# A change to a kernel

A Trainium2 kernel in raw Bass. Each change is traced through the code before it is run; then its result is given, and at the end why.

## The inputs

From the reference program:

~~~python
kernel_name = 'mk_adj_preln_d2_adj_r2_16781a'
_drawn_inputs = setup_inputs
def setup_inputs(seed: int=0):
    np.random.seed(seed)
    _w = jnp.asarray
    def _rec_inputs():
        import jax
        import jax.numpy as jnp
        _gk = jax.random.key(seed)
        x = -0.0002928 + 1 * jax.random.normal(jax.random.fold_in(_gk, 1), (4096, 256), jnp.float32)
        _a = jax.random.bernoulli(jax.random.fold_in(_gk, 2), 0.000976562, (4096, 4096))
        _af = _a.astype(jnp.float32)
        adj = _af
        return (x, adj)
    x, adj = _rec_inputs()
    def _L0_gnn_setup():
        import jax, jax.numpy as jnp
        import numpy as np
        N = 4096
        D_IN = 256
        D_OUT = 256
        NEG_BIG = -9000000000000000.0
        key = jax.random.key(seed)
        kx, ka, kw, kb, kn, ke = jax.random.split(key, 6)
        x = jax.random.normal(kx, (N, D_IN), dtype=jnp.float32)
        adj = (jax.random.uniform(ka, (N, N)) > 0.9).astype(jnp.float32)
        stdv = 1.0 / np.sqrt(D_OUT)
        weight = jax.random.uniform(kw, (D_IN, D_OUT), minval=-stdv, maxval=stdv, dtype=jnp.float32)
        bias = jax.random.uniform(kb, (D_OUT,), minval=-stdv, maxval=stdv, dtype=jnp.float32)
        node_w = jax.random.uniform(kn, (D_IN, 1), minval=-1.0, maxval=1.0, dtype=jnp.float32)
        stdv_e = 1.0 / np.sqrt(D_IN)
        edge_w = jax.random.uniform(ke, (D_IN, D_IN), minval=-stdv_e, maxval=stdv_e, dtype=jnp.float32)
        return {'x': x, 'adj': adj, 'weight': weight, 'bias': bias, 'node_w': node_w, 'edge_w': edge_w}
    _L0_gnn_all = _L0_gnn_setup()
    _L0_gnn_in = {k: v for k, v in _L0_gnn_all.items() if k in ('weight', 'bias', 'node_w', 'edge_w')}
    del _L0_gnn_all
    def _L1_gnn_setup():
        import jax, jax.numpy as jnp
        import numpy as np
        N = 4096
        DIN = 256
        DOUT = 256
        key = jax.random.key(seed)
        k1, k2, k3 = jax.random.split(key, 3)
        H_in = jax.random.normal(k1, (N, DIN), dtype=jnp.float32)
        u = jax.random.uniform(k2, (N, N), dtype=jnp.float32)
        upper = (u < 0.005).astype(jnp.float32)
        upper = jnp.triu(upper, k=1)
        A = upper + upper.T
        limit = np.sqrt(6.0 / (DIN + DOUT)).astype(np.float32)
        W = jax.random.uniform(k3, (DIN, DOUT), dtype=jnp.float32, minval=-limit, maxval=limit)
        return {'H_in': H_in, 'A': A, 'W': W}
    _L1_gnn_all = _L1_gnn_setup()
    _L1_gnn_in = {k: v for k, v in _L1_gnn_all.items() if k in ('W',)}
    del _L1_gnn_all
    return {'x': x, 'adj': adj, 'L0_gnn_weight': _L0_gnn_in['weight'], 'L0_gnn_bias': _L0_gnn_in['bias'], 'L0_gnn_node_w': _L0_gnn_in['node_w'], 'L0_gnn_edge_w': _L0_gnn_in['edge_w'], 'L1_gnn_W': _L1_gnn_in['W']}
def setup_inputs(seed=0):
    import zlib
    import numpy as np
    out = dict(_drawn_inputs(seed))
    spreads = {}
    factors = {'L0_gnn_weight': 8.0, 'L0_gnn_node_w': 8.0, 'L0_gnn_edge_w': 8.0}
    for name, (base, spread) in spreads.items():
        noise = np.random.default_rng([zlib.crc32(name.encode()), seed]).standard_normal(out[name].shape)
        drawn = base * np.exp(spread * noise) if base else spread * noise
        out[name] = jnp.asarray(drawn.astype(out[name].dtype))
    for name, factor in factors.items():
        out[name] = (out[name] * factor).astype(out[name].dtype)
    return out
~~~

## The kernel

This version passes the check below. Parts that the changes do not touch are left out, as marked.

~~~python
from contextlib import ExitStack
import concourse.bass as bass
from concourse import mybir
F32 = mybir.dt.float32
BF16 = mybir.dt.bfloat16
I32 = mybir.dt.int32
U32 = mybir.dt.uint32
ALU = mybir.AluOpType
ACT = mybir.ActivationFunctionType
AX = mybir.AxisListType
P = 128
N = 4096
D = 256
T = N // P
KC = D // P
SC = 512
NS = N // SC
NEG_BIG = -9000000000000000.0
EPS = 1e-5
RMAX = bass.bass_isa.ReduceOp.max
BLK = 256
NBLK = N // BLK
KD = 5
TOP = 16
L = TOP + 4 + 2
LO = L - KD
LC = L + LO + 1
NOWHERE = 1.0e15
BATCH = 2
NB = T // BATCH
LB = 16
CH = KD + 1
SLOTS = 6
RING = 6
LEAD = 3
ABUF = 3
GRP = 8
GROUPS = [(0, 8), (8, 16), (16, 24), (24, 30), (30, 32)]
GW = D + 1
EARLY = 8
PER_I = 6
ZTURN = 4
class Signal:
    def __init__(self, sem, per=1):
        self.sem, self.per = sem, per
    def by(self, ins):
        return ins.then_inc(self.sem, 1)
    def wait(self, eng, t, k=None):
        eng.wait_ge(self.sem, t * self.per + (self.per if k is None else k))
def edge_path(nc, flag, x, adj, w0, bias, node_w, edge_w, w1, out, table0, table1):
# ... lines 51 to 56 left out
    with ctx:
        def sb(name, shape, dt=F32):
            return ctx.enter_context(nc.sbuf_tensor(name, shape, dt))
        def bank(name):
            return ctx.enter_context(nc.psum_tensor(name, [P, SC], F32))
        def sem(name):
            return ctx.enter_context(nc.semaphore(name))
        def sig(name, per=1):
            return Signal(sem(name), per)
        X = sb("X", [P, T, D])
        G = sb("G", [P, T, GW])
        A = sb("A", [P, ABUF, N])
        AH = A[:].bitcast(BF16).rearrange("p b (n two) -> p b n two", two=2)[:, :, :, 1]
        HJ = sb("HJ", [P, SLOTS, CH, D])
        W = sb("W", [P, T, TOP + 8])
        VAL = sb("VAL", [P, T, L])
        PEN = sb("PEN", [P, T, L])
        DEG = sb("DEG", [P, T])
        CUM = sb("CUM", [P, LB, LO])
        HALF = sb("HALF", [P, T])
        NEGC = sb("NEGC", [P, T])
        NBR = sb("NBR", [P, T, CH], U32)
        ROW = sb("ROW", [P, T])
        SQ = sb("SQ", [P, T, 2])
        NATT = sb("NATT", [P, T])
        MV = sb("MV", [P, T, 2])
        VE = sb("VE", [P, GRP, 2])
# ... lines 84 to 86 left out
        RSTD = sb("RSTD", [P, T])
        NEGM = sb("NEGM", [P, T])
        DINV = sb("DINV", [P, T])
        MZ = sb("MZ", [P, KC, GW])
        EW = sb("EW", [P, KC, D])
        EWT = sb("EWT", [P, KC, D])
        W0 = sb("W0", [P, KC, D])
        W1 = sb("W1", [P, KC, D])
        BIAS = sb("BIAS", [P, D])
# ... lines 96 to 104 left out
        POW = sb("POW", [P, NBLK, P], BF16)
        C2 = sb("C2", [P, 2, BLK])
        PT = sb("PT", [P, BATCH, TOP + 2], U32)
        RES = sb("RES", [P, BATCH, TOP])
        EI = sb("EI", [P, BATCH, L], U32)
        WI = sb("WI", [P, BATCH, L], I32)
        WN = sb("WN", [P, BATCH, L], I32)
        DV = sb("DV", [P, BATCH, KD])
        PLC = sb("PLC", [P, BATCH, LO])
        LST = sb("LST", [P, LB, LC])
        DIST = sb("DIST", [P, 2, P])
        R = sb("R", [P, RING, P])
        RT = sb("RT", [P, RING, P])
        MAT = sb("MAT", [P, RING, LO])
# ... lines 119 to 121 left out
        SD = sb("SD", [P, RING, KD])
        SO = sb("SO", [P, 2])
        SM = sb("SM", [P, 2, LO])
        SR = sb("SR", [P, 2, L + 1])
        MS = sb("MS", [P, 2])
        EX = sb("EX", [P, 2, L + 1])
# ... lines 128 to 130 left out
        WE = sb("WE", [P, 2])
        DG = sb("DG", [P, 2, CH, P])
        ZT = sb("ZT", [P, 2, KC, P])
        st = sb("st", [P, 2, 6])
        HT = DG[:].rearrange("p s c n -> p (s c n)")[:, 0:4 * KC * P].rearrange("p (s c n) -> p s c n", s=4, c=KC)
        junk = sb("junk", [P, N // 2], BF16)
        YD, YS, Y2 = prod, C2, junk[:].bitcast(F32).rearrange("p (b d) -> p b d", b=4)[:, 0:2, :]
        OT = junk[:].bitcast(F32).rearrange("p (b d) -> p b d", b=4)[:, 2:4, :]
        zs = sb("zs", [P, 8])
        badm, badn = DIST[:, 0, 0:T], DIST[:, 1, 0:T]
        bC = [bank("code0"), bank("code1")]
        bL, bG, bB, bW, bZ, bO = (bank(n) for n in ("lists", "g_rows", "by_row", "at_edges", "z", "o"))
        PL = bL[:, 0:2 * LO + 1]
        BR = bB[:, 0:LO]
        WT = bW[:, 0:LO]
        PFX = bL[:, 256:256 + BATCH]
        ZROW, ZALL, ZSUM = bO[0:1, 0:P], bO[:, 264:265], bO[:, 272:273]
# ... lines 148 to 157 left out
        stored0 = [sem(f"table0_stored{i}") for i in range(T // GRP)]
        z_top, z_row, z_max, z_all, z_neg, z_exp, z_sum, z_inv, z_att = (sem(f"node_{n}") for n in ("row_max", "max_turned", "max", "max_spread", "max_negated", "exp", "sum", "inverse", "attention"))
        code, top8, cleared, found, checked = sig("coded"), sig("top8"), sig("top8_cleared"), sig("found"), sig("squares_summed", 2)
        dec = Signal(sem("decoded"), 12 + BATCH)
# ... lines 162 to 167 left out
        smask, smax, expd = sig("scores_masked", 2), sig("row_max"), sig("exponentials")
        inv, rscale = sig("row_inverse"), sig("row_scale")
        wt_ps, wedge, diag = sig("weights_at_edges"), sig("edge_weight"), sig("diagonals", CH)
        zt_ps, zt_sb, o_ps, x1, stat1, aggr1 = (sig(n) for n in ("z_product", "z_kept", "o_product", "x1", "stats1", "means1"))
        ve1, sq1, inv1, rd1, nm1 = (sig(n) for n in ("var1", "root1", "inverse1", "scale1", "negmean1"))
        h1 = sig("h1")
# ... lines 174 to 178 left out
        NGRP = T // GRP
        block = ctx.enter_context(nc.Block())
        def late(i):
            a = EARLY + PER_I * i
            return range(a, min(a + PER_I, T)) if i >= 0 else range(0)
# ... lines 184 to 193 left out
            def load(t):
                if t >= ABUF:
                    code.wait(sp, t - ABUF)
                    checked.wait(sp, t - ABUF)
                sp.dma_start(A[:, t % ABUF, :], adj_t[t]).then_inc(in_a[t % ABUF], 16)
# ... lines 199 to 216 left out
        def _(g):
# ... lines 218 to 225 left out
            def gather(t, table, sems):
                for c in range(CH):
                    g.indirect_dma_start(out=HJ[:, t % SLOTS, c, :], out_offset=None, in_=table,
                                         in_offset=bass.IndirectOffsetOnAxis(ap=NBR[:, t, c:c + 1], axis=0)).then_inc(sems[t % SLOTS], 16)
            for t in range(T):
# ... lines 231 to 233 left out
                gather(t, table0, gath)
            g.wait_ge(stored1, 16 * len(GROUPS))
            for t in range(T):
                if t < SLOTS:
# ... lines 238 to 245 left out
        def _(v):
            V = nc.vector
# ... lines 248 to 257 left out
            def v_stat(t):
                if t % GRP == 0:
                    v.wait_ge(in_x[t // GRP], 16)
                stat0.by(V.bn_stats(st[:, t % 2, :], X[:, t, :]))
                stat0.wait(v, t)
                aggr0.by(V.bn_aggr(MV[:, t, :], st[:, t % 2, :]))
            def roots0(i):
                gs = slice(i * GRP, (i + 1) * GRP)
                sq0.wait(v, i)
                rstd0.by(V.reciprocal(RSTD[:, gs], SQ0[:, i, :]))
                rstd0.wait(v, i)
                negm0.by(V.scalar_tensor_tensor(NEGM[:, gs], MV[:, gs, 0], -1.0, RSTD[:, gs], ALU.mult, ALU.mult))
            def keep_ht(t):
                turned0.wait(v, t)
                if t >= 4:
                    g_ps.wait(v, t - 4)
                ht0.by(V.tensor_copy(HT[:, t % 4].rearrange("p c n -> p (c n)"), bT[t % 2][:, 0:D]))
            def top(t):
                code.wait(v, t)
                top8.by(V.max(W[:, t, 0:8], bC[t % 2][:, 0:BLK]))
            def clear(t):
                top8.wait(v, t)
                cleared.by(V.match_replace(C2[:, t % 2, :], W[:, t, 0:8], bC[t % 2][:, 0:BLK], 0.0))
            def rest(t):
                cleared.wait(v, t)
                found.by(V.max(W[:, t, 8:16], C2[:, t % 2, :]))
            def decode(b):
                ts = slice(b * BATCH, (b + 1) * BATCH)
                ls = slice(b * BATCH % LB, b * BATCH % LB + BATCH)
                step = lambda k: dec.wait(v, b, k)
                WU = W[:, ts, :].bitcast(U32)
                found.wait(v, ts.stop - 1)
                dec.by(V.tensor_scalar(PT[:, :, 0:TOP], WU[:, :, 0:TOP], 0x7F800000, None, ALU.bitwise_and))
                step(1)
                dec.by(V.tensor_tensor(RES[:], W[:, ts, 0:TOP], PT[:, :, 0:TOP].bitcast(F32), ALU.subtract))
                step(2)
                for j in range(BATCH):
                    dec.by(V.max(W[:, b * BATCH + j, TOP:TOP + 8], RES[:, j, :]))
                step(2 + BATCH)
                dec.by(V.tensor_scalar(PT[:, :, TOP:], WU[:, :, TOP:TOP + 2], 0x7F800000, None, ALU.bitwise_and))
                step(3 + BATCH)
                dec.by(V.tensor_tensor(W[:, ts, TOP + 4:L], W[:, ts, TOP:TOP + 2], PT[:, :, TOP:].bitcast(F32), ALU.subtract))
                step(4 + BATCH)
                dec.by(V.tensor_copy(WI[:], W[:, ts, 0:L]))
                dec.by(V.tensor_scalar(EI[:], WU[:, :, 0:L], 15, 0xFF00, ALU.logical_shift_right, ALU.bitwise_and))
                dec.by(V.tensor_scalar(VAL[:, ts, :], W[:, ts, 0:L], float(BLK), None, ALU.is_ge))
                step(5 + BATCH)
                dec.by(V.tensor_scalar(WN[:], WI[:], BLK - 1, None, ALU.bitwise_and))
                step(7 + BATCH)
                dec.by(V.tensor_scalar(PEN[:, ts, :], VAL[:, ts, :], NEG_BIG, -NEG_BIG, ALU.mult, ALU.add))
                if b >= LB // BATCH:
                    listed.wait(v, (b - LB // BATCH + 1) * BATCH - 1)
                step(8 + BATCH)
                dec.by(V.scalar_tensor_tensor(LST[:, ls, 0:L], EI[:], -float(135 * BLK + N), WN[:], ALU.add, ALU.add))
                dec.by(V.reduce_sum(DEG[:, ts], VAL[:, ts, :], AX.X))
                for j in range(BATCH):
                    t = b * BATCH + j
                    ins = V.tensor_tensor_scan(CUM[:, t % LB, :], VAL[:, t, KD:L], VAL[:, t, KD:L], 0.0, ALU.add, ALU.bypass)
                ins.then_inc(count.sem, 1)
                step(10 + BATCH)
                dec.by(V.tensor_tensor(DV[:], LST[:, ls, 0:KD], VAL[:, ts, 0:KD], ALU.mult))
                count.wait(v, b)
                half.by(V.tensor_scalar(HALF[:, ts], CUM[:, ls, LO - 1], 0.5, -0.5, ALU.mult, ALU.add))
                step(12 + BATCH)
                nbrd.by(V.tensor_scalar(NBR[:, ts, 0:KD], DV[:], float(N), float(N), ALU.add, ALU.min))
            def positions(b):
                ts = slice(b * BATCH, (b + 1) * BATCH)
                ls = slice(b * BATCH % LB, b * BATCH % LB + BATCH)
                prefix.wait(v, b)
                place.by(V.tensor_tensor(PLC[:], CUM[:, ls, :], PFX.unsqueeze(2).broadcast_to([P, BATCH, LO]), ALU.add))
                half.wait(v, b)
                place.by(V.scalar_tensor_tensor(NEGC[:, ts], PFX, -1.0, HALF[:, ts], ALU.mult, ALU.subtract))
                place.wait(v, b, 1)
                place.by(V.tensor_tensor(LST[:, ls, L:L + LO], PLC[:], VAL[:, ts, KD:L], ALU.mult))
            def rows_matrix(t):
                dist.wait(v, t)
                if t >= RING:
                    wt_ps.wait(v, t - RING)
                rmat.by(V.tensor_scalar(R[:, t % RING, :], DIST[:, t % 2, :], HALF[:, t:t + 1], None, ALU.is_le))
            def matches(t):
                listed.wait(v, t)
                match.by(V.tensor_scalar(MAT[:, t % RING, :], PL[:, LO:2 * LO], par1[:], None, ALU.is_equal))
                row.by(V.tensor_copy(ROW[:, t:t + 1], PL[:, 2 * LO:]))
            def neighbours(t):
                match.wait(v, t)
                jr.by(V.tensor_tensor_reduce(out=tl[:], in0=PL[:, 0:LO], in1=MAT[:, t % RING, :], scale=1.0, scalar=0.0,
                                             op0=ALU.mult, op1=ALU.add, accum_out=js[:]))
            def last_neighbour(t):
                jr.wait(v, t)
                nbr.by(V.tensor_scalar(NBR[:, t, KD:CH], js[:], float(N), float(N), ALU.add, ALU.min))
            def edge_matrix(t, signal):
                row.wait(v, t)
                signal.by(V.tensor_scalar(RT[:, t % RING, :], col1[:], ROW[:, t:t + 1], None, ALU.is_equal))
            def direct_score(t, k):
                n = CH * t + k
                if k == 0:
                    v.wait_ge(gath[t % SLOTS], 16 * CH * (t // SLOTS + 1))
                    g_sb.wait(v, t)
                if n >= 2:
                    v.wait_ge(score.sem, n - 1)
                score.by(V.tensor_tensor_reduce(out=prod[:, n % 2], in0=G[:, t, 0:D], in1=HJ[:, t % SLOTS, k, :], scale=1.0, scalar=0.0,
                                                op0=ALU.mult, op1=ALU.add, accum_out=SD[:, t % RING, k:k + 1]))
            def edge_score(t):
                n = CH * t + KD
                gexp.wait(v, t)
                v.wait_ge(score.sem, n - 1)
                score.by(V.tensor_tensor_reduce(out=prod[:, n % 2], in0=bG[:, 0:D], in1=HJ[:, t % SLOTS, KD, :], scale=1.0, scalar=0.0,
                                                op0=ALU.mult, op1=ALU.add, accum_out=SO[:, t % 2:t % 2 + 1]))
            def place_score(t):
                score.wait(v, t)
                scm.by(V.tensor_scalar(SM[:, t % 2, :], MAT[:, t % RING, :], SO[:, t % 2:t % 2 + 1], None, ALU.mult))
            def mask(t):
                if t >= 2:
                    expd.wait(v, t - 2)
                smask.by(V.tensor_tensor(SR[:, t % 2, 0:KD], PEN[:, t, 0:KD], SD[:, t % RING, :], ALU.subtract))
                srow.wait(v, t)
                smask.by(V.tensor_tensor(SR[:, t % 2, KD:L], PEN[:, t, KD:L], BR, ALU.subtract))
            def row_max(t):
                smask.wait(v, t)
                smax.by(V.tensor_reduce(MS[:, t % 2:t % 2 + 1], SR[:, t % 2, :], AX.X, ALU.min))
            def diagonal(t, k):
                if k == 0:
                    expd.wait(v, t)
                    if t >= 2:
                        zt_ps.wait(v, t - 2)
                diag.by(V.tensor_scalar(DG[:, t % 2, k, :], ident[:], EX[:, t % 2, k:k + 1], None, ALU.mult))
            def edge_weight(t):
                wt_ps.wait(v, t)
                wedge.by(V.tensor_tensor_reduce(out=tl[:], in0=WT, in1=MAT[:, t % RING, :], scale=1.0, scalar=0.0,
                                                op0=ALU.mult, op1=ALU.add, accum_out=WE[:, t % 2:t % 2 + 1]))
            def weighted_matrix(t):
                wedge.wait(v, t)
                diag.by(V.tensor_scalar(DG[:, t % 2, KD, :], RT[:, t % RING, :], WE[:, t % 2:t % 2 + 1], None, ALU.mult))
            def inverse(t):
                expd.wait(v, t)
                inv.by(V.reciprocal(rs[:, t % 4:t % 4 + 1], es[:, t % 4:t % 4 + 1]))
            def row_scale(t):
                inv.wait(v, t)
                rscale.by(V.tensor_tensor(rsn[:, t % 2:t % 2 + 1], rs[:, t % 4:t % 4 + 1], NATT[:, t:t + 1], ALU.mult))
            def attended(t):
                o_ps.wait(v, t)
                rscale.wait(v, t)
                if t % GRP == 0:
                    xb.wait(v, t // GRP)
                x1.by(V.scalar_tensor_tensor(X[:, t, :], bO[:, 0:D], rsn[:, t % 2:t % 2 + 1], X[:, t, :], ALU.mult, ALU.add))
            def stats1(t):
                x1.wait(v, t)
                stat1.by(V.bn_stats(st[:, t % 2, :], X[:, t, :]))
            def means1(t):
                stat1.wait(v, t)
                aggr1.by(V.bn_aggr(MV[:, t, :], st[:, t % 2, :]))
            def norm_a(i):
                a, b = GROUPS[i]
                aggr1.wait(v, b - 1)
                V.tensor_scalar_add(VE[:, 0:b - a, 0], MV[:, a:b, 1], EPS)
                ve1.by(V.tensor_scalar_add(VE[:, 0:b - a, 1], DEG[:, a:b], 1.0))
            def norm_b(i):
                a, b = GROUPS[i]
                sq1.wait(v, i)
                inv1.by(V.reciprocal(RT2[:, 0:b - a], RT2[:, 0:b - a]))
                inv1.wait(v, i)
                V.tensor_copy(DINV[:, a:b], RT2[:, 0:b - a, 1])
                rd1.by(V.tensor_tensor(RSTD[:, a:b], RT2[:, 0:b - a, 0], RT2[:, 0:b - a, 1], ALU.mult))
                rd1.wait(v, i)
                nm1.by(V.scalar_tensor_tensor(NEGM[:, a:b], MV[:, a:b, 0], -1.0, RSTD[:, a:b], ALU.mult, ALU.mult))
            def variance0(i):
                aggr0.wait(v, (i + 1) * GRP - 1)
                ve0.by(V.tensor_scalar_add(VE0[:, i, :], MV[:, i * GRP:(i + 1) * GRP, 1], EPS))
            for i in range(NGRP):
                for t in range(i * GRP, (i + 1) * GRP):
                    v_stat(t)
                    if i >= 1 and t % GRP == 1:
                        roots0(i - 1)
                variance0(i)
                if i == 0:
                    v.wait_ge(m_ps, 1)
                    V.tensor_copy(MZ[:, :, 0:D], bO[:].rearrange("p (c n) -> p c n", c=KC)).then_inc(m_sb, 1)
                    for k in range(NBLK):
                        ins = V.tensor_scalar(POW[:, k, :], ident[:], float(BLK << k), None, ALU.mult)
                    ins.then_inc(c_dve, 1)
            roots0(NGRP - 1)
            for n in range(LEAD):
                top(n)
                clear(n)
                rest(n)
                if n == BATCH - 1:
                    decode(0)
                    keep_ht(0)
                    keep_ht(1)
                    positions(0)
            for t in range(2, EARLY):
                keep_ht(t)
            def add_bias(i):
                v.wait_ge(in_n, 32)
                h0.wait(v, (i + 1) * GRP - 1)
                xb.by(V.tensor_tensor(X[:, i * GRP:(i + 1) * GRP, :], X[:, i * GRP:(i + 1) * GRP, :],
                                      BIAS[:].unsqueeze(1).broadcast_to([P, GRP, D]), ALU.add))
            def node_max(i, k):
                if i == ZTURN and k == 0:
                    g_sb.wait(v, T - 1)
                    V.reduce_max(zs[:, 0:1], G[:, :, D], AX.X).then_inc(z_top, 1)
                if i == ZTURN and k == 1:
                    v.wait_ge(z_row, 1)
                    V.reduce_max(zs[0:1, 1:2], ZROW, AX.X).then_inc(z_max, 1)
                if i == ZTURN and k == 2:
                    v.wait_ge(z_all, 1)
                    V.tensor_scalar_mul(zs[:, 2:3], ZALL, -1.0).then_inc(z_neg, 1)
            def node_scale(i, k):
                if i == ZTURN + 1 and k == 0:
                    v.wait_ge(z_sum, 1)
                    V.reciprocal(zs[:, 5:6], ZSUM).then_inc(z_inv, 1)
                if i == ZTURN + 1 and k == 1:
                    v.wait_ge(z_inv, 1)
                    V.tensor_scalar_mul(NATT[:], NATT[:], zs[:, 5:6]).then_inc(z_att, 1)
                    v.wait_ge(z_att, 1)
            for i in range(T + 7):
                f, u, w, c, z = i + LEAD < T, i < T, 0 <= i - 3 < T, 0 <= i - 4 < T, 0 <= i - 6 < T
                if u:
                    rows_matrix(i)
                node_max(i, 0)
                if w:
                    direct_score(i - 3, 0)
                node_scale(i, 0)
                if w:
                    direct_score(i - 3, 1)
                if c:
                    mask(i - 4)
                if w:
                    direct_score(i - 3, 2)
                if c:
                    row_max(i - 4)
                node_max(i, 1)
                node_scale(i, 1)
                if w:
                    direct_score(i - 3, 3)
                if u:
                    matches(i)
                if w:
                    direct_score(i - 3, 4)
                if u:
                    neighbours(i)
                node_max(i, 2)
                if c:
                    diagonal(i - 4, 0)
                    diagonal(i - 4, 1)
                if u:
                    last_neighbour(i)
                    edge_matrix(i, rtm)
                if c:
                    for k in range(2, KD):
                        diagonal(i - 4, k)
                    edge_weight(i - 4)
                for t in late(i):
                    keep_ht(t)
                if i < NGRP:
                    add_bias(i)
                if f:
                    top(i + LEAD)
                if c:
                    weighted_matrix(i - 4)
                    inverse(i - 4)
                if f:
                    clear(i + LEAD)
                if w:
                    edge_score(i - 3)
                if z:
                    row_scale(i - 6)
                    attended(i - 6)
                if w:
                    place_score(i - 3)
                if f:
                    rest(i + LEAD)
                if z:
                    stats1(i - 6)
                for n, (_, b) in enumerate(GROUPS):
                    if b == i - 6:
                        norm_b(n)
                if f and (i + LEAD) % BATCH == BATCH - 1:
                    decode((i + LEAD) // BATCH)
                if z:
                    means1(i - 6)
                for n, (_, b) in enumerate(GROUPS):
                    if b == i - 5:
                        norm_a(n)
                if i % BATCH == BATCH - 1 and i + 1 < T:
                    positions((i + 1) // BATCH)
            checked.wait(v, T - 1)
            V.tensor_reduce(badn, SQ[:], AX.X, ALU.add).then_inc(end_d, 1)
            v.wait_ge(end_d, 1)
            V.tensor_tensor(badm, badn, DEG[:], ALU.not_equal).then_inc(end_d, 1)
            v.wait_ge(end_d, 2)
            V.tensor_tensor(badn, HALF[:], NEGC[:], ALU.subtract).then_inc(end_d, 1)
            v.wait_ge(end_d, 3)
            V.scalar_tensor_tensor(badn, badn, float(P - 1), badm, ALU.is_gt, ALU.max).then_inc(end_d, 1)
            v.wait_ge(end_d, 4)
            V.reduce_max(zs[:, 6:7], badn, AX.X).then_inc(end_d, 1)
            zt_ps.wait(v, T - 1)
            for t in range(T + 3):
                if t < T:
                    if t >= RING:
                        y_ps.wait(v, t - RING)
                    edge_matrix(t, rt1)
                    v.wait_ge(g1[t % SLOTS], 16 * CH * (t // SLOTS + 1))
                    if t >= 2:
                        yd.wait(v, t - 2)
                    ysum.by(V.tensor_reduce(YD[:, t % 2, :], HJ[:, t % SLOTS, 0:KD, :].rearrange("p k d -> p d k"), AX.X, ALU.add))
                if 0 <= t - 3 < T:
                    n = t - 3
                    o1_sb.wait(v, n)
                    if n >= 2:
                        v.wait_ge(stored[n % 2], 16 * (n // 2))
                    o_add.by(V.tensor_tensor(OT[:, n % 2, :], Y2[:, n % 2, :], X[:, n, :], ALU.add))
                if t < T:
                    ysum.wait(v, t)
                    y_ps.wait(v, t)
                    if t >= 2:
                        turned1.wait(v, t - 2)
                    yd.by(V.tensor_tensor(YS[:, t % 2, :], bY[t % 2][:, 0:D], YD[:, t % 2, :], ALU.add))
            v.wait_ge(end_p, 1)
            V.tensor_copy(flag[:], zs[:, 7:8]).then_inc(end_d, 1)
            v.wait_ge(end_d, 6)
        @block.scalar
        def _(a):
            S_ = nc.scalar
            def squares(t, j):
                if j == 0:
                    a.wait_ge(in_a[t % ABUF], 16 * (t // ABUF + 1))
                if 2 * t + j >= 1:
                    a.wait_ge(checked.sem, 2 * t + j)
                checked.by(S_.activation(junk[:], A[:, t % ABUF, j * (N // 2):(j + 1) * (N // 2)], ACT.Square, accum_out=SQ[:, t, j:j + 1]))
            def g_keep(t):
                g_ps.wait(a, t)
                a.wait_ge(stored0[t // GRP], 16)
                g_sb.by(S_.copy(G[:, t, :], bP[t % 2][:, 0:GW]))
            def distance(t):
                place.wait(a, t // BATCH, 2)
                if t >= 2:
                    rmat.wait(a, t - 2)
                dist.by(S_.activation(DIST[:, t % 2, :], epos[:], ACT.Abs, bias=NEGC[:, t:t + 1]))
            def exponent(t):
                smax.wait(a, t)
                if t >= 2:
                    inv.wait(a, t - 2)
                    diag.wait(a, t - 2)
                    wt_ps.wait(a, t - 2)
                expd.by(S_.activation(EX[:, t % 2, :], SR[:, t % 2, :], ACT.Exp, bias=MS[:, t % 2:t % 2 + 1], scale=-1.0, accum_out=es[:, t % 4:t % 4 + 1]))
            def keep_z(t):
                zt_ps.wait(a, t)
                if t >= 2:
                    o_ps.wait(a, t - 2)
                zt_sb.by(S_.copy(ZT[:, t % 2].rearrange("p c n -> p (c n)"), bZ[:, 0:D]))
            def next_h(t):
                for n, (b, _) in enumerate(GROUPS):
                    if b == t:
                        nm1.wait(a, n)
                h1.by(S_.activation(G[:, t, 0:D], X[:, t, :], ACT.Relu, bias=NEGM[:, t:t + 1], scale=RSTD[:, t:t + 1]))
                for b, e in GROUPS:
                    if t == e - 1:
                        h1.wait(a, t)
                        a.dma_start(t1_t[:, b:e, :], G[:, b:e, 0:D]).then_inc(stored1, 16)
            for i in range(NGRP):
                ve0.wait(a, i)
                sq0.by(S_.activation(SQ0[:, i, :], VE0[:, i, :], ACT.Sqrt))
                negm0.wait(a, i)
                for t in range(i * GRP, (i + 1) * GRP):
                    h0.by(S_.activation(G[:, t, 0:D], X[:, t, :], ACT.Relu, bias=NEGM[:, t:t + 1], scale=RSTD[:, t:t + 1]))
            for n in range(LEAD):
                squares(n, 0)
                squares(n, 1)
                if n == 1:
                    distance(0)
                    for t in range(4):
                        g_keep(t)
            for t in range(4, EARLY):
                g_keep(t)
            def node_exp(i):
                if i == ZTURN:
                    a.wait_ge(z_neg, 1)
                    S_.activation(NATT[:], G[:, :, D], ACT.Exp, bias=zs[:, 2:3], accum_out=zs[:, 3:4]).then_inc(z_exp, 1)
            made = 0
            ready = 0
            for i in range(T + 7):
                f = i + LEAD < T
                if f and i >= 3:
                    squares(i + LEAD, 0)
                if 0 <= i - 4 < T:
                    exponent(i - 4)
                if 0 <= i - 5 < T:
                    keep_z(i - 5)
                for t in late(i):
                    g_keep(t)
                node_exp(i)
                if i + 1 < T and (i + 1) % BATCH > 0:
                    distance(i + 1)
                if f and i < 3:
                    squares(i + LEAD, 0)
                if f:
                    squares(i + LEAD, 1)
                for _ in range(3 if i + LEAD >= T else 1):
                    if made < ready:
                        next_h(made)
                        made += 1
                for n, (b, e) in enumerate(GROUPS):
                    if e == i - 5:
                        while made < ready:
# ... lines 663 to 666 left out
                    if e == i - 6:
                        ready = e
                if i + 1 < T and (i + 1) % BATCH == 0:
                    distance(i + 1)
            while made < T:
# ... lines 672 to 686 left out
        def _(pe):
            MM = nc.tensor.matmul
# ... lines 689 to 694 left out
            pe.wait_ge(ewt_sb, 1)
            for k in range(KC):
                for d in range(KC):
                    mm = MM(bO[:, k * D:(k + 1) * D], EWT[:, d, k * P:(k + 1) * P], EWT[:, d, :], start=d == 0, stop=d == KC - 1)
            mm.then_inc(m_ps, 1)
            pe.wait_ge(m_sb, 1)
            pe.wait_ge(in_n, 32)
            pe.wait_ge(c_dve, 8)
            def turn0(t):
                h0.wait(pe, t)
                if t >= 2:
                    ht0.wait(pe, t - 2)
                for c in range(KC):
                    mm = nc.tensor.transpose(bT[t % 2][:, c * P:(c + 1) * P], G[:, t, c * P:(c + 1) * P], ident[:])
                turned0.by(mm)
            def product0(t):
                ht0.wait(pe, t)
                if t >= 2:
                    g_sb.wait(pe, t - 2)
                for c in range(KC):
                    mm = MM(bP[t % 2][:, 0:GW], HT[:, t % 4, c, :], MZ[:, c, :], start=c == 0, stop=c == KC - 1)
                g_ps.by(mm)
            def codes(t):
                pe.wait_ge(in_a[t % ABUF], 16 * (t // ABUF + 1))
                if t >= 2:
                    cleared.wait(pe, t - 2)
                MM(bC[t % 2][:, 0:BLK], ones_row[:], iota_row[:], start=True, stop=False)
                for k in range(NBLK):
                    mm = MM(bC[t % 2][:, 0:BLK], POW[:, k, :], AH[:, t % ABUF, k * BLK:(k + 1) * BLK], start=False, stop=k == NBLK - 1)
                code.by(mm)
            def prefixes(b):
                count.wait(pe, b)
                if b >= 1:
                    row.wait(pe, b * BATCH - 1)
                    jr.wait(pe, b * BATCH - 1)
                prefix.by(MM(PFX, below[:], CUM[:, b * BATCH % LB:b * BATCH % LB + BATCH, LO - 1], start=True, stop=True))
            def to_edges(t):
                rmat.wait(pe, t)
                place.wait(pe, t // BATCH)
                if t >= 1:
                    row.wait(pe, t - 1)
                    jr.wait(pe, t - 1)
                listed.by(MM(PL, R[:, t % RING, :], LST[:, t % LB, KD:], start=True, stop=True))
            def g_edges(t):
                g_sb.wait(pe, t)
                if t >= 1:
                    score.wait(pe, t - 1)
                gexp.by(MM(bG[:, 0:D], R[:, t % RING, :], G[:, t, 0:D], start=True, stop=True))
            def by_row(t):
                scm.wait(pe, t)
                rtm.wait(pe, t)
                if t >= 1:
                    smask.wait(pe, t - 1)
                else:
                    g_sb.wait(pe, T - 1)
                srow.by(MM(BR, RT[:, t % RING, :], SM[:, t % 2, :], start=True, stop=True))
            def to_weights(t):
                expd.wait(pe, t)
                if t >= 1:
                    wedge.wait(pe, t - 1)
                wt_ps.by(MM(WT, R[:, t % RING, :], EX[:, t % 2, KD:L], start=True, stop=True))
            def weighted(t):
                diag.wait(pe, t)
                if t >= 1:
                    zt_sb.wait(pe, t - 1)
                for d in range(KC):
                    for c in range(CH):
                        mm = MM(bZ[:, d * P:(d + 1) * P], HJ[:, t % SLOTS, c, d * P:(d + 1) * P], DG[:, t % 2, c, :], start=c == 0, stop=c == CH - 1)
                zt_ps.by(mm)
            def attended(t):
                zt_sb.wait(pe, t)
                if t == 0:
                    pe.wait_ge(z_inv, 1)
                else:
                    x1.wait(pe, t - 1)
                for d in range(KC):
                    mm = MM(bO[:, 0:D], ZT[:, t % 2, d, :], W0[:, d, :], start=d == 0, stop=d == KC - 1)
                o_ps.by(mm)
            for n in range(LEAD):
                codes(n)
                if n == BATCH - 1:
                    turn0(0)
                    turn0(1)
                    product0(0)
                    product0(1)
                    prefixes(0)
            for t in range(2, EARLY):
                turn0(t)
                product0(t)
            for i in range(T + 7):
                if 0 <= i - 5 < T:
                    weighted(i - 5)
                if i < T:
                    to_edges(i)
                for t in late(i):
                    turn0(t)
                    product0(t)
                if i == ZTURN:
                    pe.wait_ge(z_top, 1)
                    MM(ZROW, zs[:, 0:1], ident[:], start=True, stop=True).then_inc(z_row, 1)
                    pe.wait_ge(z_max, 1)
                    MM(ZALL, ones[0:1, :], zs[0:1, 1:2], start=True, stop=True).then_inc(z_all, 1)
                if i == ZTURN + 1:
                    pe.wait_ge(z_exp, 1)
                    MM(ZSUM, ones[:], zs[:, 3:4], start=True, stop=True).then_inc(z_sum, 1)
                if 0 <= i - 4 < T:
                    to_weights(i - 4)
                if 0 <= i - 3 < T:
                    g_edges(i - 3)
                if i + LEAD < T:
                    codes(i + LEAD)
                if i == ZTURN:
                    pe.wait_ge(in_w, 32)
                if 0 <= i - 5 < T:
                    attended(i - 5)
                if 0 <= i - 3 < T:
                    by_row(i - 3)
                if i % BATCH == BATCH - 1 and i + 1 < T:
                    prefixes((i + 1) // BATCH)
            def gathered_sum(t):
                s = t % SLOTS
                if t >= 2:
                    yd.wait(pe, t - 2)
                MM(bY[t % 2][:, 0:D], ident[:], G[:, t, 0:D], start=True, stop=False)
                pe.wait_ge(g1[s], 16 * CH * (t // SLOTS + 1))
                rt1.wait(pe, t)
                y_ps.by(MM(bY[t % 2][:, 0:D], RT[:, t % RING, :], HJ[:, s, KD, :], start=False, stop=True))
            def turn1(t):
                yd.wait(pe, t)
                if t >= 2:
                    y_sb.wait(pe, t - 2)
                for c in range(KC):
                    mm = nc.tensor.transpose(bT[t % 2][:, c * P:(c + 1) * P], YS[:, t % 2, c * P:(c + 1) * P], ident[:])
                turned1.by(mm)
            def convolved(t):
                y_sb.wait(pe, t)
                if t >= 2:
                    o1_sb.wait(pe, t - 2)
                for d in range(KC):
                    mm = MM(bP[t % 2][:, 0:D], ZT[:, t % 2, d, :], W1[:, d, :], start=d == 0, stop=d == KC - 1)
                o1_ps.by(mm)
            h1.wait(pe, T - 1)
            for t in range(T + 2):
                if t < T:
                    gathered_sum(t)
                if 0 <= t - 1 < T:
                    turn1(t - 1)
                if 0 <= t - 2 < T:
                    convolved(t - 2)
class Chain:
    def __init__(self, sem, per=0, base=0):
        self.sem, self.per, self.base, self.n = sem, per, base, 0
    def done(self, ins):
        self.n += 1
        ins.then_inc(self.sem, 1)
    def at(self, turn, k):
        return turn * self.per + (self.base + k)
    def link(self, eng, turn, ins):
        self.done(ins)
        eng.wait_ge(self.sem, self.at(turn, self.n))
def general_path(nc, flag, x, adj, w0, bias, node_w, edge_w, w1, out, table):
    adj_t = adj.rearrange("(t p) n -> t p n", p=P)
    table_t = table.rearrange("(t p) d -> t p d", p=P)
    out_t = out.rearrange("(t p) d -> t p d", p=P)
    with ExitStack() as ctx:
        def sb(name, shape, dt=F32):
            return ctx.enter_context(nc.sbuf_tensor("general_" + name, shape, dt))
        def ps(name):
            return ctx.enter_context(nc.psum_tensor("general_" + name, [P, SC], F32))
        def sem(name):
            return ctx.enter_context(nc.semaphore(name))
        X = sb("X", [P, T, D])
        QT = sb("QT", [P, KC, N])
        SUP = sb("SUP", [P, T, D])
        AT = sb("AT", [P, N])
        S = sb("S", [P, N])
        PT = sb("PT", [P, 2, SC])
        W0 = sb("W0", [P, KC, D])
        EW = sb("EW", [P, KC, D])
        W1 = sb("W1", [P, KC, D])
        NW = sb("NW", [P, KC])
        BIAS = sb("BIAS", [P, D])
        ident = sb("ident", [P, P])
        xc = sb("xc", [P, D])
        hn = sb("hn", [P, D])
        hT = sb("hT", [P, KC, P])
        qs = sb("qs", [P, KC, P])
        tmp = sb("tmp", [P, SC])
        Z = sb("Z", [P, T])
        NATT = sb("NATT", [P, T])
        DI = sb("DI", [P, T])
        sm = sb("sm", [P, 16])
        c1 = lambda i: sm[:, i:i + 1]
        psS = [ps(f"psS{i}") for i in range(2)]
        psT = [ps(f"psT{i}") for i in range(2)]
        psQ, psO, psZ = ps("psQ"), ps("psO"), ps("psZ")
        g_in = sem("g_inputs")
        g_adj = sem("g_adj")
        g_id = sem("g_identity")
        g_tab = sem("g_table")
        g_back = sem("g_table_back")
        g_out = sem("g_out")
        g_pool = sem("g_pool")
        dsem = [sem(f"g_dve{i}") for i in range(4)]
        asem = [sem(f"g_act{i}") for i in range(4)]
        psem = [sem(f"g_pe{i}") for i in range(4)]
        D1, D2, D3 = 10, 45, 3
        A1, A2, A3 = 3, 11, 9
        P1, P2, P3 = 2, 17, 18
        block = ctx.enter_context(nc.Block())
        def layernorm(v, ch, t, src, act_sem, act_at):
            ch.link(v, t, nc.vector.tensor_scalar_mul(xc[:], src, 1.0))
            ch.link(v, t, nc.vector.reduce_sum(c1(0), xc[:], AX.X))
            ch.link(v, t, nc.vector.tensor_scalar_mul(c1(1), c1(0), -1.0 / D))
            ch.link(v, t, nc.vector.tensor_scalar_add(xc[:], xc[:], c1(1)))
            ch.link(v, t, nc.vector.tensor_tensor_reduce(out=tmp[:, 0:D], in0=xc[:], in1=xc[:], scale=1.0, scalar=0.0,
                                                         op0=ALU.mult, op1=ALU.add, accum_out=c1(2)))
            ch.link(v, t, nc.vector.tensor_scalar(c1(3), c1(2), 1.0 / D, EPS, ALU.mult, ALU.add))
            v.wait_ge(act_sem, act_at)
            ch.link(v, t, nc.vector.reciprocal(c1(5), c1(4)))
            ch.link(v, t, nc.vector.tensor_scalar(hn[:], xc[:], c1(5), 0.0, ALU.mult, ALU.max))
        @block.sync
        def _(sp):
            wanted = sp.value_load(flag[0:1, 0:1])
# ... lines 919 to 946 left out
        def _(g):
            wanted = g.value_load(flag[0:1, 0:1])
            with g.If(wanted > 0):
                g.memset(ident[:], 0.0).then_inc(g_id, 1)
                g.wait_ge(g_id, 1)
                g.affine_select(out=ident[:], in_=ident[:], compare_op=ALU.not_equal, fill=1.0, base=0,
                                pattern=[[-1, P]], channel_multiplier=1).then_inc(g_id, 1)
                g.wait_ge(dsem[1], 1)
                g.partition_all_reduce(c1(7), c1(6), P, bass.bass_isa.ReduceOp.max).then_inc(g_pool, 1)
                g.wait_ge(asem[1], 1)
                g.partition_all_reduce(c1(10), c1(9), P, bass.bass_isa.ReduceOp.add).then_inc(g_pool, 1)
            g.nop()
# ... lines 959 to 1057 left out
                def turn(src):
                    for c in range(KC):
                        mm = nc.tensor.transpose(psT[0][:, c * P:(c + 1) * P], src[:, c * P:(c + 1) * P], ident[:])
                    return mm
# ... lines 1062 to 1074 left out
                def transposes(src, g):
                    for k in range(SC // P):
                        b = g * (SC // P) + k
                        mm = nc.tensor.transpose(psT[g % 2][:, k * P:(k + 1) * P], src[:, b * P:(b + 1) * P], ident[:])
                    return mm
                def products(g):
                    for k in range(SC // P):
                        b = g * (SC // P) + k
                        mm = nc.tensor.matmul(psO[:, 0:D], PT[:, g % 2, k * P:(k + 1) * P], SUP[:, b, :], start=b == 0, stop=b == T - 1)
                    return mm
# ... lines 1085 to 1123 left out
def build(nc, x, adj, w0, bias, node_w, edge_w, w1, out):
    with nc.sbuf_tensor("flag", [P, 1], I32) as flag:
        table0 = nc.dram_tensor("h0_rows", [N + 1, D], F32, kind="Internal").ap()
        table1 = nc.dram_tensor("h1_rows", [N + 1, D], F32, kind="Internal").ap()
        edge_path(nc, flag, x, adj, w0, bias, node_w, edge_w, w1, out, table0, table1)
        general_path(nc, flag, x, adj, w0, bias, node_w, edge_w, w1, out, table1[0:N, :])
_INS = ["x", "adj", "L0_gnn_weight", "L0_gnn_bias", "L0_gnn_node_w", "L0_gnn_edge_w", "L1_gnn_W"]
def kernel(**inputs):
# ... lines 1132 to 1137 left out
    for name in _INS:
        a = _np.ascontiguousarray(inputs[name])
        arrays[f"in_{name}_dram"] = a
        args.append(nc.dram_tensor(f"in_{name}_dram", a.shape, _mybir.dt.from_np(a.dtype), kind="ExternalInput").ap())
    args.append(nc.dram_tensor("out_0_dram", (N, D), _mybir.dt.float32, kind="ExternalOutput").ap())
# ... lines 1143 to 1146 left out
~~~

## The check

Each version is built for the chip and then run in the instruction-level simulator with its race detector on. The run must end, and the outputs must be finite and agree with the reference within bounds. A version can fail by a data race, a semaphore race, a deadlock, NaN or inf, wrong values, a read of memory that it has not written, or a refusal by the build. The simulator fills memory that was never written with NaN and refuses most reads of bytes that still belong to an earlier tile.

## Change 1, to the kernel above

~~~diff
--- before.py
+++ after.py
@@ -475,72 +475,76 @@
                 if u:
                     rows_matrix(i)
                 node_max(i, 0)
+                node_scale(i, 0)
                 if w:
                     direct_score(i - 3, 0)
-                node_scale(i, 0)
+                node_scale(i, 1)
+                if c:
+                    mask(i - 4)
+                if z:
+                    row_scale(i - 6)
                 if w:
                     direct_score(i - 3, 1)
                 if c:
-                    mask(i - 4)
-                if w:
-                    direct_score(i - 3, 2)
-                if c:
                     row_max(i - 4)
                 node_max(i, 1)
-                node_scale(i, 1)
-                if w:
-                    direct_score(i - 3, 3)
+                if z:
+                    attended(i - 6)
                 if u:
                     matches(i)
                 if w:
-                    direct_score(i - 3, 4)
+                    direct_score(i - 3, 2)
+                node_max(i, 2)
                 if u:
                     neighbours(i)
-                node_max(i, 2)
-                if c:
-                    diagonal(i - 4, 0)
-                    diagonal(i - 4, 1)
+                if w:
+                    direct_score(i - 3, 3)
                 if u:
                     last_neighbour(i)
                     edge_matrix(i, rtm)
                 if c:
-                    for k in range(2, KD):
-                        diagonal(i - 4, k)
+                    diagonal(i - 4, 0)
+                    diagonal(i - 4, 1)
+                if w:
+                    direct_score(i - 3, 4)
+                if c:
+                    diagonal(i - 4, 2)
+                if w:
+                    edge_score(i - 3)
+                if c:
+                    diagonal(i - 4, 3)
+                    diagonal(i - 4, 4)
+                if w:
+                    place_score(i - 3)
+                if c:
                     edge_weight(i - 4)
+                    inverse(i - 4)
                 for t in late(i):
                     keep_ht(t)
                 if i < NGRP:
                     add_bias(i)
+                if z:
+                    stats1(i - 6)
+                if c:
+                    weighted_matrix(i - 4)
                 if f:
                     top(i + LEAD)
-                if c:
-                    weighted_matrix(i - 4)
-                    inverse(i - 4)
+                if z:
+                    means1(i - 6)
                 if f:
                     clear(i + LEAD)
-                if w:
-                    edge_score(i - 3)
-                if z:
-                    row_scale(i - 6)
-                    attended(i - 6)
-                if w:
-                    place_score(i - 3)
+                if i % BATCH == BATCH - 1 and i + 1 < T:
+                    positions((i + 1) // BATCH)
+                for n, (_, b) in enumerate(GROUPS):
+                    if b == i - 5:
+                        norm_a(n)
                 if f:
                     rest(i + LEAD)
-                if z:
-                    stats1(i - 6)
                 for n, (_, b) in enumerate(GROUPS):
                     if b == i - 6:
                         norm_b(n)
                 if f and (i + LEAD) % BATCH == BATCH - 1:
                     decode((i + LEAD) // BATCH)
-                if z:
-                    means1(i - 6)
-                for n, (_, b) in enumerate(GROUPS):
-                    if b == i - 5:
-                        norm_a(n)
-                if i % BATCH == BATCH - 1 and i + 1 < T:
-                    positions((i + 1) // BATCH)
             checked.wait(v, T - 1)
             V.tensor_reduce(badn, SQ[:], AX.X, ALU.add).then_inc(end_d, 1)
             v.wait_ge(end_d, 1)
@@ -797,20 +801,20 @@
                 if i == ZTURN + 1:
                     pe.wait_ge(z_exp, 1)
                     MM(ZSUM, ones[:], zs[:, 3:4], start=True, stop=True).then_inc(z_sum, 1)
+                if 0 <= i - 3 < T:
+                    g_edges(i - 3)
                 if 0 <= i - 4 < T:
                     to_weights(i - 4)
-                if 0 <= i - 3 < T:
-                    g_edges(i - 3)
                 if i + LEAD < T:
                     codes(i + LEAD)
                 if i == ZTURN:
                     pe.wait_ge(in_w, 32)
+                if i % BATCH == BATCH - 1 and i + 1 < T:
+                    prefixes((i + 1) // BATCH)
+                if 0 <= i - 3 < T:
+                    by_row(i - 3)
                 if 0 <= i - 5 < T:
                     attended(i - 5)
-                if 0 <= i - 3 < T:
-                    by_row(i - 3)
-                if i % BATCH == BATCH - 1 and i + 1 < T:
-                    prefixes((i + 1) // BATCH)
             def gathered_sum(t):
                 s = t % SLOTS
                 if t >= 2:
~~~

### Trace

1. The hunks, in order.
 - Vector loop, first part: `node_scale(i, 0)` and `node_scale(i, 1)` move up (`zs`, `NATT`, bank bO). `mask`, `row_scale` and `attended` also move up (SR, bank bB, `rsn`, X, bank bO).
 - Vector loop, middle: `direct_score` 2 to 4, `neighbours`, `node_max(i, 2)` and the diagonals interleave differently (prod, SD, bank bL, DG). `edge_score` and `place_score` move ahead of `edge_weight` and of `for t in late(i): keep_ht(t)` (bank bG, SO, SM; signals `gexp`, `score`, `scm`, `ht0`).
 - Vector loop, tail: `stats1`, `weighted_matrix`, `top`, `means1`, `clear`, `positions`, `norm_a` and `rest` are reordered (st, MV, DG, C2, PLC, LST, bank bL).
 - TensorE loop: `g_edges` goes before `to_weights`; `prefixes` and `by_row` go before `attended`.
 No shape, slot count or semaphore is new.

2. Early scale and attention. At i=5, `node_scale(5, 0)` waits for `z_sum`, which comes from TensorE turn 5 after `z_exp`. ACT issues that exponential in its turn 4, after `z_neg` from `node_max(4, 2)`. `z_att` is waited for in turn 5, and `row_scale(0)` first runs at i=6, so NATT is ready. `attended(0)` at i=6 waits for `o_ps` turn 0, issued in TensorE turn 5 after `z_inv`, also set in vector turn 5. Considered alone, these have a forward order.

3. `mask(i - 4)` and `row_max`. `mask(0)` at i=4 needs `srow` from TensorE `by_row(0)` in turn 3, which needs `place_score(0)` in vector turn 3. Whether turn 3 finishes is therefore decisive; steps 5 and 6 take it.

4. Score counting. For tile 0 the indices are n=0 to 4 direct and n=5 for the edge, still issued in that order. The waits `score >= n-1` are 1, 2, 3 at n=2, 3, 4 and 4 at n=5. The order inside a tile is unchanged, so prod's two halves stay protected.

5. Does `edge_score` wait for a product that lies behind a later vector instruction? It begins with `gexp.wait(v, t)`, and the only printed increment is in TensorE `g_edges(t)`. The trips of `late(i)`: EARLY=8 and PER_I=6 give 8..13 at i=0, 14..19 at i=1, 20..25 at i=2, 26..31 at i=3, and empty from i=4.
 - i=0..2: `w` is false (`0 <= i - 3` fails), so no `edge_score` runs and `keep_ht` serves TensorE as before.
 - i=3: `w` is true with tile 0, and `late(3)` is still 26..31. This is the one turn in which both exist.

6. Turn 3 by hand.
 - TensorE order: `to_edges(3)`, then `for t in late(i)` with `turn0(26)` and `product0(26)`, and so on to 31, and only then `g_edges(0)`. The swap with `to_weights` leaves `g_edges` below the late loop.
 - `product0(26)` opens with `ht0.wait(pe, 26)`. That count comes only from vector `keep_ht(26)`, in `late(3)`; vector turns 0 to 2 reach tile 25.
 - Vector order now: `direct_score(0, 4)`, `diagonal` (skipped, `c` false), `edge_score(0)`, `place_score(0)`, and only then `keep_ht(26)`.
 - `edge_score(0)` waits for `gexp` 1; TensorE stands at `ht0` 27. Vector cannot reach `keep_ht(26)`, and TensorE cannot reach `g_edges(0)`.
 Can TensorE pass the wait? The Trainium skill's TensorE page says its reorder window pulls only LDWEIGHTS ahead, while MATMULs stay in program order; the vector queue is strict FIFO. Both engines' waits stand in their instruction streams. The cycle does not depend on timing. In the old order `keep_ht` stood before `edge_score`, so TensorE could finish 26..31 and then issue `g_edges(0)`.

7. Could another fault come before turn 3? In turns 0 to 2 the changes amount to `positions` moving before `rest`, and `last_neighbour` and `edge_matrix` staying after `neighbours`. `positions(1)` at i=1 waits for `prefix`; TensorE's `prefixes(1)` waits for `count` from `decode(1)` in vector turn 0, and for `row` and `jr` of tile 1, both earlier in vector turn 1. PFX and PL share bank bL, and those two waits keep the product away from the vector reads. `clear` and `rest` keep their order on C2. No earlier fault follows.

8. The remaining swaps. `prefixes` before `by_row` in TensorE turn 3 needs `matches(3)` and `neighbours(3)`, which vector issues before `edge_score`; it adds no second cycle. DG's slot KD is still written after `diagonal(…, 0)` has waited for `zt_ps`.

9. Weighing. The certain fault is the cycle in turn 3: vector holds at `gexp` for tile 0 and TensorE at `ht0` for tile 26. No data race is found before it, and the values never reach the output. The forecast is a deadlock, with the gather and other partly omitted lines unable to free either wait.

Verdict before the run: it deadlocks (chance of passing: 3 in 100).

### Result

The version deadlocked.

~~~text
DeadlockException: Deadlock detected!
simulate(): machine quiescent with 5 timeline(s) still parked — deadlock:
  Core 0: PE waits for DVE, DVE waits for PE.
  The program has branches, so an instruction said to be still to come may never run.
  Core 0: PE is stuck at I-6090 (EventSemaphore, just before kernel.py:719): h0T_kept (Sem126) is 26 and must be >= 27. DVE I-1946 (TensorCopy, kernel.py:274) would add 1, but comes 5 instructions after I-1940, where DVE is stuck; 5 more instructions would add to it.
  Core 0: DVE is stuck at I-1940 (EventSemaphore, just before kernel.py:364): g_at_edges (Sem167) is 0 and must be >= 1. PE I-6134 (Matmult, kernel.py:746) would add 1, but comes 33 instructions after I-6090, where PE is stuck; 31 more instructions would add to it.
  Core 0: SP is stuck at I-94 (EventSemaphore, just before kernel.py:198): coded (Sem142) is 6 and must be >= 7. PE I-6153 (Matmult, kernel.py:727) would add 1, but comes 51 instructions after I-6090, where PE is stuck; 25 more instructions would add to it.
  Core 0: ACT is stuck at I-5006 (EventSemaphore, just before kernel.py:595): g_product (Sem127) is 26 and must be >= 27. PE I-6092 (Matmult, kernel.py:719) would add 1, but comes 2 instructions after I-6090, where PE is stuck; 5 more instructions would add to it.
  Core 0: PL is stuck at I-317 (RegisterMove, just before kernel.py:228): nbr (Sem158) is 4 and must be >= 5. DVE I-2006 (TensorScalarPtr, kernel.py:347) would add 1, but comes 44 instructions after I-1940, where DVE is stuck; 27 more instructions would add to it.
~~~

## Trying a fix

Step 6 found it: PE I-6090 is the wait of `product0(26)` for `h0T_kept` 27, DVE I-1940 that of `edge_score(0)` for `g_at_edges` 1. SP, ACT and PL wait on these two. The repair puts the `late(i)` loop just before `edge_score`.

~~~diff
--- before.py
+++ after.py
@@ -510,4 +510,6 @@
                 if c:
                     diagonal(i - 4, 2)
+                for t in late(i):
+                    keep_ht(t)
                 if w:
                     edge_score(i - 3)
@@ -520,6 +522,4 @@
                     edge_weight(i - 4)
                     inverse(i - 4)
-                for t in late(i):
-                    keep_ht(t)
                 if i < NGRP:
                     add_bias(i)
~~~

In turn 3 `keep_ht(26)` to `keep_ht(31)` now come before the wait for `gexp`, so TensorE finishes its late loop and reaches `g_edges(0)`. HT shares bytes with DG, but the first diagonals run in turn 4, behind `by_row(0)` and its wait for `g_sb` of tile 31. Turns 4 to 6 never ran; recounting `node_max`, `node_scale`, `attended` and `prefixes` gives forward orders. The left-out lines remain a small risk. Chance of passing: 90 in 100.

The patched version passed the check.

The run confirms that the cycle of turn 3 is gone and that the later turns pass in the simulator; the patched version was not run on a chip. The patch cures the fault and gives up only the move of `edge_score` and `place_score` ahead of the `late(i)` loop. By the code, issuing `g_edges(i - 3)` before TensorE's late loop would also break the cycle; that was not run, and the banks behind `bT` and `bP` are assigned in left-out lines, so whether `bG` would stay clear of the late products is not shown.

## Why change 1 failed

The rule is that a wait may not stand in front of work that the other engine needs before it issues the awaited increment. It comes from the waits in the code and from the message. On a chip (not run) it would hang too: the Trainium skill's page on debugging hangs lists an unsatisfiable set of semaphore waits as a cause.

The trace in hindsight. The forecast was right. Step 6 decided it, after step 5 found that turn 3 is the one turn with both `late` tiles and an `edge_score`; both hold. Step 7's claim that nothing fails earlier is settled by the stop itself at turn 3. What steps 2, 3 and 8 say of later turns was not reached in the failing run; the patched version, which keeps those reorderings, ran through them in the simulator.

To carry over. When a wait on one engine is moved ahead of work, check whether the other engine needs that work, directly or through a third engine, before it issues the awaited increment. Test the turns where both conditional ranges overlap, here turn 3 alone.
